# A change to a kernel

A Trainium2 kernel in raw Bass. Each change is traced through the code before it is run; then its result is given, and at the end why.

## The inputs

From the reference program:

~~~python
kernel_name = 'mk_adaln_d4_jaxref_r8_15a42c'
~~~

The reference program's inputs, by name, type and shape:

~~~text
L0_attn_x: float32 [16, 256, 256]
L0_attn_log_decay: float32 [16]
L0_attn_Wq: float32 [256, 256]
L0_attn_Wk: float32 [256, 256]
L0_attn_Wv: float32 [256, 256]
L0_attn_Wo: float32 [256, 256]
L0_attn_Wg1: float32 [256, 16]
L0_attn_Wg2: float32 [16, 256]
L0_attn_norm_w: float32 [256]
L0_ffn_lut: float32 [16]
L0_ffn_gate_idx: int32 [688, 256]
L0_ffn_up_idx: int32 [688, 256]
L0_ffn_down_idx: int32 [256, 688]
L0_c: float32 [16, 256]
L0_wmod: float32 [256, 1536]
L1_attn_Wq: float32 [256, 256]
L1_attn_Wk: float32 [256, 256]
L1_attn_Wv: float32 [256, 256]
L1_attn_Wo: float32 [256, 256]
L1_attn_lq1: float32 [8]
L1_attn_lk1: float32 [8]
L1_attn_lq2: float32 [8]
L1_attn_lk2: float32 [8]
L1_ffn_gate_w: float32 [8, 256]
L1_ffn_expert_w: float32 [8, 256, 256]
L1_ffn_expert_b: float32 [8, 256]
L1_c: float32 [16, 256]
L1_wmod: float32 [256, 1536]
L2_attn_B: float32 [128, 256]
L2_attn_C: float32 [256, 128]
L2_attn_D: float32 [256]
L2_ffn_weight: float32 [256, 256]
L2_ffn_lora_A: float32 [8, 16, 256]
L2_ffn_lora_B: float32 [8, 256, 16]
L2_ffn_router_w: float32 [8, 256]
L2_c: float32 [16, 256]
L2_wmod: float32 [256, 1536]
L3_attn_w_qkv: float32 [256, 768]
L3_attn_w_out: float32 [256, 256]
L3_attn_decay_param: float32 [16]
L3_ffn_select_weight: float32 [8, 256, 8]
L3_ffn_select_mean_diff: float32 [8, 256]
L3_ffn_imp_center: float32 [8]
L3_ffn_imp_slope: float32 [8]
L3_ffn_lora_update: float32 [8, 256, 8]
L3_ffn_lora_degen: float32 [8, 256, 8]
L3_ffn_bias_w: float32 [8, 256]
L3_ffn_debias_w: float32 [8, 256]
L3_c: float32 [16, 256]
L3_wmod: float32 [256, 1536]
~~~

## The kernel

This version passes the check below. Parts that the changes do not touch are left out, as marked.

~~~python
import math
from contextlib import ExitStack
import numpy as np
import concourse.bass as bass
from concourse import mybir
F32 = mybir.dt.float32
BF16 = mybir.dt.bfloat16
I32 = mybir.dt.int32
ALU = mybir.AluOpType
ACT = mybir.ActivationFunctionType
AX = mybir.AxisListType
P = 128
B = 16
T = 256
TT = T // P
D = 256
KH = D // P
LAYERS = 4
SECTIONS = 6
LN_EPS = 1e-5
HEADS = 16
HD = D // HEADS
INTER = 688
FT = -(-INTER // P)
LUT = 16
# ... lines 26 to 33 left out
class Idx:
    def __init__(self, reg, off):
        self.reg, self.off = reg, off
    def __add__(self, k):
        return Idx(self.reg, self.off + k)
    def __sub__(self, k):
        return Idx(self.reg, self.off - k)
    @property
    def n(self):
        return self.off if self.reg is None else self.reg + self.off
    @property
    def par(self):
        return self.off % 2
    @property
    def ok(self):
        return self.reg is not None or 0 <= self.off < B
class Sig:
    def __init__(self, sem, base, per):
        self.sem, self.base, self.per = sem, base, per
    def __call__(self, b, k=None):
        k = self.per if k is None else k
        if b.reg is None:
            v = self.base + self.per * b.off + k
            assert v > 0
            return self.sem, v
        return self.sem, b.reg * self.per + (self.base + self.per * b.off + k)
class Signals:
    def __init__(self, sig):
# ... lines 62 to 67 left out
        self.bias_ps, self.clip, self.den_ps, self.e, self.ed = \
            sig("bias_ps"), sig("clip"), sig("den_ps"), sig("e"), sig("ed")
# ... lines 70 to 83 left out
        self.parts, self.pick, self.picked, self.prob, self.pv = \
            sig("parts"), sig("pick"), sig("picked"), sig("prob"), sig("pv")
# ... lines 86 to 97 left out
def slots(eng, slot, first, steady, last):
    lo, hi = steady
    assert lo % 2 == 0 and hi % 2 == 0 and hi > lo
    for i in range(first, lo):
# ... lines 102 to 107 left out
def layout(**inputs):
# ... lines 109 to 113 left out
    out["c"] = np.ascontiguousarray(np.stack([two(a[f"L{i}_c"].T) for i in range(LAYERS)], 1))
    out["wmod"] = np.stack([a[f"L{i}_wmod"] for i in range(LAYERS)])
    ident = np.eye(P, dtype=f)
    out["ident"] = ident
# ... lines 118 to 136 left out
    out["l0_idx"] = np.concatenate([two(a["L0_ffn_gate_idx"].T).reshape(P, -1), two(a["L0_ffn_up_idx"].T).reshape(P, -1),
                                    down.reshape(P, -1)], 1)
    out["l0_lut"] = a["L0_ffn_lut"]
    out["iota"] = np.arange(16, dtype=f)
# ... lines 141 to 151 left out
    out["ident_b"] = ident.astype(bf)
# ... lines 153 to 175 left out
def build(nc, ins, y_out, first=0, last=8):
    ctx = ExitStack()
    with ctx:
        def sem(name):
            return ctx.enter_context(nc.semaphore(name))
        taken = {}
        def sb(name, shape, dt=F32, stack=ctx):
            taken[stack] = taken.get(stack, 0) + math.prod(shape[1:]) * (2 if dt == BF16 else 4)
            return stack.enter_context(nc.sbuf_tensor(name, shape, dt))
        common = ["stat_raw", "stat", "rstd_raw", "rstd", "xn", "xT", "h", "hfree", "y", "x"]
        per_phase = {
            "L0_attn": {"q_ps": 1, "k_ps": 1, "v_ps": 1, "q": 1, "k": 1, "v": 1, "kg": 1, "qdec": 1, "kdec": 1,
                        "gate_ps": 1, "state_ps": 1, "gate": 1, "state": 1, "score": 8, "prob": 8, "pv": 8, "oT": 1,
                        "otok_ps": 2, "u": 2, "sq": 1, "ms": 1, "rn_raw": 1, "rn": 1, "og": 1, "ogT_ps": 1, "ogT": 1,
                        "y_ps": 1, "pick": 1, "picked": 1},
# ... lines 191 to 199 left out
            "L3_attn": {"q_ps": 1, "k_ps": 1, "q": 1, "k": 1, "eq": 1, "ek": 1, "v": 1, "scan": 1, "sumk": 1,
                        "num": 1, "qs": 1, "den_ps": 1, "clip": 1, "rden": 1, "o": 1, "y_ps": 1},
# ... lines 202 to 210 left out
        for p in range(first, last):
# ... lines 212 to 215 left out
        def ga_loaded(pl, b):
            v = 16 * (B // 2) * pl + 16 * (b.off // 2 + 1)
            return ga_in[b.par], v if b.reg is None else b.reg * 8 + v
        x_in = [sem("x_in_first"), sem("x_in_rest")]
        const_in = sem("const_in")
        idx_in = sem("idx_in")
        wmod_in = [sem("wmod_in0"), sem("wmod_in1")]
        ga_scr = sem("ga_scratch")
        w_in = [sem(f"w_in_{p}") for p in range(8)]
        out_done = sem("out_done")
        mod_sems = {n: sem("mod_" + n) for n in ("silu", "rows_ps", "rows", "col_ps", "col", "sign", "clip", "both", "ga")}
        X = sb("X", [P, B, TT, D])
        ident = sb("ident", [P, P])
        cT = sb("cT", [P, LAYERS, KH, B])
        scT = sb("scT", [P, LAYERS, KH, B])
        modT = sb("modT", [P, 2 * LAYERS, 2, KH, B])
# ... lines 232 to 238 left out
        zero = sb("zero", [P, 1])
# ... lines 240 to 250 left out
        y_sb = [sb(f"y_sb{i}", [P, TT, D]) for i in range(2)]
        ga_dram = nc.dram_tensor("ga_dram", (2 * LAYERS, B, D), F32, kind="Internal").ap()
        PS = ctx.enter_context(nc.psum_tensor("PS", [P, 8, 512], F32))
        half_set = sem("half_set")
        kmask_in = [sem("kmask_in0"), sem("kmask_in1")]
        setup = {n: sem("set_" + n) for n in ("exp", "wo", "zero", "decay", "pads", "dexp", "dsum", "ddec",
# ... lines 257 to 259 left out
        work = ExitStack()
# ... lines 261 to 265 left out
        work = ExitStack()
# ... lines 267 to 272 left out
        work = ExitStack()
# ... lines 274 to 284 left out
        l3_mx, l3_ht, l3_oms = wbuf("l3_mx", [NS + E, T]), wbuf("l3_ht", [P, TT, D]), wbuf("l3_oms", [P, TT])
        l3_n, l3_z, l3_zz = sb("l3_n", [E, T], F32, work), sb("l3_z", [E, T], F32, work), sb("l3_zz", [NS + E, T], F32, work)
        l3_ez, l3_ee, l3_y1 = sb("l3_ez", [P, TT, E], F32, work), sb("l3_ee", [P, TT, E], F32, work), sb("l3_y1", [P, TT, D], F32, work)
        work.close()
        lut_w = sb("lut_w", [P, 2 * KH * INTER + FT * D])
        l2_dd_set = sem("l2_dd_set")
        ffn_size = max(taken[w] for w in taken if w is not ctx)
# ... lines 292 to 299 stand in the diff
        l2_b = sb("l2_b", [P, KH, P], F32, work)
        l2_c = sb("l2_c", [P, D], F32, work)
        l2_d = sb("l2_d", [P, KH], F32, work)
        l2_dd = sb("l2_dd", [P, KH, P], F32, work)
        l2_st = [sb(f"l2_st{i}", [P, T], F32, work) for i in range(2)]
        work.close()
        work = ExitStack()
        l0_pick = sb("l0_pick", [P, 2 * KH * INTER + FT * D], F32, work)
        l0_idx = sb("l0_idx", [P, 2 * KH * INTER + FT * D], I32, work)
        kmask = wbuf("l0_kmask", [P, 8, KH, T])
# ... lines 310 to 325 left out
        l0_lut = sb("l0_lut", [P, LUT], F32, work)
        iota = sb("iota", [P, LUT], F32, work)
        qT, kT = wbuf("l0_qT", [P, KH, T]), wbuf("l0_kT", [P, KH, T], 1)
        vpad = wbuf("l0_vpad", [P, TT, HEADS, 32])
# ... lines 330 to 337 left out
        work = ExitStack()
# ... lines 339 to 359 left out
        before = taken[work] - 4 * (3 * T + 2 * FT * T) + 9 * 1024
        work = ExitStack()
        sb("before", [P, before // 4], F32, work)
# ... lines 363 to 365 left out
        work = ExitStack()
# ... lines 367 to 381 left out
        def xb(b):
            return X[:, bass.ds(b.n, 1), :, :].rearrange("p a t d -> p (a t) d")
        def has(pl, b):
            return pl > 0 or b.ok
        def ln_stats(dve, pl, s, b):
            if pl == 0:
                if b.reg is None and b.off < 4:
                    dve.wait_ge(x_in[0], 16)
                else:
                    dve.wait_ge(x_in[1], 16)
# ... lines 392 to 401 left out
        def ln_rstd(pool, pl, s, b):
# ... lines 403 to 405 left out
            pool.tensor_tensor(rs[b.par][:, :], mv[b.par][:, :, 1], eps[:, 0:TT], ALU.add).then_inc(s.rstd_raw.sem, 1)
# ... lines 407 to 416 left out
        def ln_transpose(pe, pl, s, b):
# ... lines 418 to 420 left out
            for kh in range(KH):
                for t in range(TT):
                    last_ = pe.transpose(PS[:, 0, kh * T + t * P:kh * T + (t + 1) * P],
                                         xn[b.par][:, t, kh * P:(kh + 1) * P], ident[:, :])
            last_.then_inc(s.xT.sem, 1)
        def modulate(act, pl, s, b):
            sub = first + pl
# ... lines 428 to 430 left out
            for kh in range(KH):
                last_ = act.activation(hT[b.par][:, kh, :], PS[:, 0, kh * T:(kh + 1) * T], ACT.Identity,
                                       bias=modT[:, sub, 0, kh, bass.ds(b.n, 1)],
                                       scale=modT[:, sub, 1, kh, bass.ds(b.n, 1)])
            last_.then_inc(s.h.sem, 1)
        def gate_load(sp, pl, s, b):
            if has(pl, b - 2):
                sp.wait_ge(*s.y(b - 2))
            sp.dma_start(ga_sb[b.par][:, :], ga_dram[first + pl, bass.ds(b.n, 1), :].rearrange("a d -> (a d)")
                         .partition_broadcast(P)).then_inc(ga_in[b.par], 16)
        def gated(dve, pl, s, b, out_ps):
# ... lines 442 to 444 left out
            dve.tensor_tensor(y_sb[b.par][:, :, :], out_ps, ga_sb[b.par][:, :].unsqueeze(1).broadcast_to([P, TT, D]),
                              ALU.mult).then_inc(s.y.sem, 1)
        def add_to_x(pool, pl, s, b):
            pool.wait_ge(*s.y(b))
            pool.tensor_tensor(xb(b), xb(b), y_sb[b.par][:, :, :], ALU.add).then_inc(s.x.sem, 1)
        def psum_free(pe, pl):
            if pl > 0:
                pe.wait_ge(*sigs[pl - 1].y(Idx(None, B - 1)))
            elif first > 0:
                mod_done(pe)
        def memory_free(eng, pl):
            if pl > 0:
                if first + pl == 1:
                    eng.wait_ge(*sigs[pl - 1].x(Idx(None, B - 1)))
            elif first > 0:
                mod_done(eng)
        def mod_done(eng):
            eng.wait_ge(ga_scr, 16 * LAYERS)
            eng.wait_ge(mod_sems["col"], LAYERS)
        begun = {}
        depth = lambda step, pl: (2 if step in (ln_stats, ln_rstd) else 1) + (1 if first + pl == 2 else 0)
        def ahead(step, eng, pl, i, k):
            b = i + k
            if b.reg is not None or b.off < B:
                if b.ok and (b.reg is not None or b.off >= begun.get((step, pl), 0)):
                    step(eng, pl, sigs[pl], b)
            elif i.off < B and pl + 1 < len(sigs) and b.off - B < depth(step, pl + 1):
                step(eng, pl + 1, sigs[pl + 1], Idx(None, b.off - B))
                begun[step, pl + 1] = b.off - B + 1
        M = mod_sems
        def mod_tensor(pe):
            pe.wait_ge(const_in, 16 * n_const)
            pe.wait_ge(M["silu"], 1)
            for i in range(LAYERS):
                pe.wait_ge(wmod_in[i % 2], 16 * (i // 2 + 1))
                if i:
                    pe.wait_ge(M["rows"], i)
                for n in range(3):
                    for kh in range(KH):
                        last_ = pe.matmul(PS[0:B, 1 + n, :], scT[:, i, kh, :], wmod[i % 2][:, kh, n * 512:(n + 1) * 512],
                                          start=kh == 0, stop=kh == KH - 1)
                last_.then_inc(M["rows_ps"], 1)
                pe.wait_ge(M["rows"], i + 1)
                if i:
                    pe.wait_ge(M["col"], i)
                for sub in range(2):
                    for c in range(2):
# ... lines 492 to 508 stand in the diff
                dve.wait_ge(M["col_ps"], i + 1)
                cols = PS[:, 4, 0:8 * B].rearrange("p (s c k) -> p s c k", s=2, c=2)
# ... lines 511 to 533 stand in the diff
            return PS[0:rows, i, :]
        def kmask_ready(b):
            v = 16 * 8 * (b.off // 2 + 1)
            return kmask_in[b.par], v if b.reg is None else b.reg * 64 + v
        def l0a_tensor(pe, pl, s):
            psum_free(pe, pl)
            pe.wait_ge(w_in[0], 16 * len(weights[0]))
            pe.wait_ge(setup["wo"], 1)
            pe.wait_ge(setup["pads"], 1)
            def project(b):
                h = hT[b.par]
                pe.wait_ge(*s.h(b))
                if b.reg is not None or b.off >= 1:
# ... lines 547 to 563 left out
                for kh in range(KH):
                    last_ = pe.matmul(PS[0:HD, 2, D:D + T], l0_wg1[:, kh, :], h[:, kh, :], start=kh == 0, stop=kh == 1)
                last_.then_inc(s.hfree.sem, 1)
            def gate_state(b):
# ... lines 568 to 574 left out
                for m in range(KH):
                    last_ = pe.matmul(bank(2)[:, m * D:(m + 1) * D], kdec[b.par][:, m * P:(m + 1) * P],
                                      vpad[b.par][:, 0, 8 * m:8 * m + 8, :], start=True, stop=True)
                last_.then_inc(s.state_ps.sem, 1)
            def values(b, u):
# ... lines 580 to 583 left out
                o = PS[:, 6 + g // 2, (g % 2 * 2 + t) * P:(g % 2 * 2 + t + 1) * P]
# ... lines 585 to 588 left out
                for j in range(4):
                    last_ = pe.matmul(o[32 * j:32 * j + 32], vpad[b.par][:, t, 4 * g + j, :], prob[u % 4][:, j, :],
                                      start=t == 0, stop=True)
                last_.then_inc(s.pv.sem, 1)
            def by_token(b):
                pe.wait_ge(*s.oT(b))
                for t in range(TT):
                    for g in range(4):
                        last_ = pe.transpose(bank(3 + t)[:, g * P:(g + 1) * P], oT[:, g, t, :], ident[:, :])
                    last_.then_inc(s.otok_ps.sem, 1)
            def normed_T(b):
                pe.wait_ge(*s.og(b))
                for kh in range(KH):
                    for t in range(TT):
                        last_ = pe.transpose(bank(3)[:, kh * T + t * P:kh * T + (t + 1) * P],
                                             og_sb[:, t, kh * P:(kh + 1) * P], ident[:, :])
# ... lines 605 to 639 left out
            def t_scores(b, u):
# ... lines 641 to 649 left out
                for j in range(4):
                    h = 4 * g + j
                    last_ = pe.matmul(bank(3 + u % 3)[:, j * P:(j + 1) * P], kmask[b.par][:, h % 8, h // 8, t * P:(t + 1) * P],
# ... lines 653 to 655 left out
        def l0a_scalar(act, pl, s):
# ... lines 657 to 663 left out
            def slot(i):
                b = i
                if b.ok:
# ... lines 667 to 678 left out
                    act.activation(vpad[b.par][:, :, :, 0:HD].rearrange("p t h e -> p (t h) e"),
# ... lines 680 to 686 left out
                    act.activation(g1T[b.par][:, :], PS[0:HD, 2, D:D + T], ACT.Copy).then_inc(s.kg.sem, 1)
                if (i - 1).ok:
# ... lines 689 to 691 left out
                    act.activation(oT[:, :, :, :].rearrange("p g t c -> p (g t c)"), PS[:, 6:8, :].rearrange("p a n -> p (a n)"),
                                   ACT.Copy).then_inc(s.oT.sem, 1)
                if (i - 2).ok:
                    act.wait_ge(*s.ogT_ps(i - 2))
                    if (i - 3).ok:
                        act.wait_ge(*s.y_ps(i - 3))
                    act.activation(ogT_sb[:, :, :].rearrange("p k t -> p (k t)"), bank(3), ACT.Copy).then_inc(s.ogT.sem, 1)
                if b.ok:
                    act.wait_ge(*s.gate_ps(b))
                    act.activation(gate[b.par][:, :, :].rearrange("p t d -> p (t d)"), bank(1), ACT.Tanh, scale=0.5)\
# ... lines 702 to 714 stand in the diff
            last_.then_inc(setup["wo"], 1)
# ... lines 716 to 729 stand in the diff
                        dve.wait_ge(*s.otok_ps(b, t + 1))
                        if t == 0:
                            dve.wait_ge(*s.gate(b))
                            if (b - 1).ok:
                                dve.wait_ge(*s.sq(b - 1))
                        dve.scalar_tensor_tensor(u_sb[:, t, :].rearrange("p (h e) -> p h e", e=HD),
                                                 gate[b.par][:, t, :].rearrange("p (h e) -> p h e", e=HD), 1.0,
                                                 bank(3 + t).rearrange("p (h e) -> p h e", e=32)[:, :, 0:HD],
                                                 ALU.add, ALU.mult).then_inc(s.u.sem, 1)
# ... lines 739 to 756 left out
                if not (i - 1).ok and (i - 2).ok:
                    mean_square(i - 2)
                    norm(i - 2)
                ahead(ln_apply, dve, pl, i, 1)
                if i.ok:
                    dve.wait_ge(*s.state_ps(i))
# ... lines 763 to 768 stand in the diff
            def mean_square(b):
                dve.wait_ge(*s.sq(b))
                if (b - 1).ok:
                    dve.wait_ge(*s.rn(b - 1))
                dve.tensor_reduce(ms_sb[:, :], sq_sb[:, :, :].rearrange("p t (h e) -> p (t h) e", e=HD), AX.X, ALU.add)\
                   .then_inc(s.ms.sem, 1)
            def norm(b):
                dve.wait_ge(*s.rn(b))
                if (b - 1).ok:
                    dve.wait_ge(*s.ogT_ps(b - 1))
                dve.tensor_tensor(og_sb[:, :, :].rearrange("p t (h e) -> p (t h) e", e=HD),
                                  u_sb[:, :, :].rearrange("p t (h e) -> p (t h) e", e=HD),
                                  ms_sb[:, :].unsqueeze(2).broadcast_to([P, TT * HEADS, HD]), ALU.mult).then_inc(s.og.sem, 1)
# ... lines 782 to 788 stand in the diff
                ahead(ln_rstd, pool, pl, i, 2)
                if (i - 2).ok:
                    b = i - 2
                    pool.wait_ge(*s.u(b))
                    pool.tensor_tensor(sq_sb[:, :, :], u_sb[:, :, :], u_sb[:, :, :], ALU.mult).then_inc(s.sq.sem, 1)
                    pool.wait_ge(*s.ms(b))
                    pool.tensor_tensor(ms_sb[:, :], ms_sb[:, :], eps_sum[:, 0:TT * HEADS], ALU.add).then_inc(s.rn_raw.sem, 1)
# ... lines 796 to 805 left out
                if i.ok:
                    pool.wait_ge(*s.pick(i))
                    pool.tensor_tensor(lut_w[:, :], lut_w[:, :], l0_pick[:, :], ALU.add).then_inc(s.picked.sem, 1)
# ... lines 809 to 811 left out
        def l0a_sync(sp, pl, s, i):
            if i.ok:
                sp.wait_ge(*s.k(i))
                for r in range(8):
                    sp.dma_start(kmask[i.par][16 * r:16 * r + 16, r, :, :], kT[0][16 * r:16 * r + 16, :, :])\
                      .then_inc(kmask_in[i.par], 16)
        gate_w = lut_w[:, 0:KH * INTER].rearrange("p (k n) -> p k n", k=KH)
        up_w = lut_w[:, KH * INTER:2 * KH * INTER].rearrange("p (k n) -> p k n", k=KH)
        down_w = lut_w[:, 2 * KH * INTER:].rearrange("p (m d) -> p m d", m=FT)
        rows_of = lambda m: min(P, INTER - m * P)
        def l0f_tensor(pe, pl, s):
            psum_free(pe, pl)
            def slot(i):
                if i.ok:
                    pe.wait_ge(*s.h(i))
                    for m in range(FT):
# ... lines 828 to 832 left out
                        for n, w in enumerate((gate_w, up_w)):
                            for kh in range(KH):
                                last_ = pe.matmul(PS[0:r, 1 + m % 3, n * T:(n + 1) * T], w[:, kh, m * P:m * P + r],
# ... lines 836 to 858 left out
        def l0f_scalar(act, pl, s):
            memory_free(act, pl)
            def slot(i):
                if i.ok:
                    for m in range(FT):
# ... lines 864 to 869 left out
                        act.activation(act_sb[m % 3][0:r, :], PS[0:r, 1 + m % 3, 0:T], ACT.Silu).then_inc(s.gate.sem, 1)
# ... lines 871 to 875 left out
        def l0f_vector(dve, pl, s):
            memory_free(dve, pl)
            def slot(i):
# ... lines 879 to 881 left out
                if i.ok:
                    for m in range(FT):
# ... lines 884 to 887 left out
                        dve.tensor_tensor(hid[i.par][0:r, m, :], act_sb[m % 3][0:r, :], PS[0:r, 1 + m % 3, T:2 * T],
# ... lines 889 to 895 left out
        def l3a_tensor(pe, pl, s):
            psum_free(pe, pl)
            pe.wait_ge(w_in[6], 16 * len(weights[6]))
            def slot(i):
# ... lines 900 to 911 left out
                if (i - 1).ok:
                    b = i - 1
                    pe.wait_ge(*s.qs(b))
                    if (b - 1).ok:
                        pe.wait_ge(*s.clip(b - 1))
# ... lines 917 to 944 left out
        def l3a_vector(dve, pl, s):
            memory_free(dve, pl)
            def slot(i):
                ahead(ln_stats, dve, pl, i, 2)
                ahead(ln_apply, dve, pl, i, 1)
                if i.ok:
                    for n, done, ready in ((0, s.q, s.eq), (1, s.k, s.ek)):
# ... lines 952 to 955 left out
                        dve.scalar_tensor_tensor(l3_qk[n][:, :, :].rearrange("p k t -> p (k t)"), l3_e[n][:, :], 1.0, l3_r[n][:, :],
                                                 ALU.min, ALU.add).then_inc(done.sem, 1)
                    dve.wait_ge(*s.k(i))
                    for m in range(KH):
                        last_ = dve.tensor_tensor_scan(l3_sk[:, m, :], l3_dec[:, m:m + 1].broadcast_to([P, T]), l3_qk[1][:, m, :],
                                                       0.0, ALU.mult, ALU.add)
# ... lines 962 to 966 left out
                    for m in range(KH):
                        last_ = dve.tensor_tensor_scan(l3_skv[:, m, :], l3_dec[:, m:m + 1].broadcast_to([P, T]), l3_kv[:, m, :],
                                                       0.0, ALU.mult, ALU.add)
                    last_.then_inc(s.scan.sem, 1)
                if (i - 1).ok:
# ... lines 972 to 975 left out
                    dve.tensor_scalar(l3_den[:, :], bank(4), EPS_DEN, None, ALU.max).then_inc(s.clip.sem, 1)
                    dve.wait_ge(*s.clip(b))
# ... lines 978 to 983 left out
            dve.tensor_scalar(l3_dec[:, :], l3_dec[:, :], 1.0, None, ALU.add).then_inc(setup["dsum"], 1)
# ... lines 985 to 1012 left out
        def logit_bank(pl):
            return bank(7 if PHASES[first + pl] == "L2_ffn" else 5)
# ... lines 1015 to 1023 left out
        def first_of(dve, link, vals, top, one):
            link(dve.tensor_reduce(top, vals, AX.X, ALU.max))
            link(dve.tensor_tensor(rt_eq[:, :, :], vals, top.unsqueeze(2).broadcast_to([P, TT, E]), ALU.is_equal))
            link(dve.tensor_tensor(rt_eq[:, :, :], rt_eq[:, :, :], rank[:, :, :], ALU.mult))
            link(dve.tensor_reduce(rt_r[:, :], rt_eq[:, :, :], AX.X, ALU.max))
            link(dve.tensor_tensor(one, rank[:, :, :], rt_r[:, :].unsqueeze(2).broadcast_to([P, TT, E]), ALU.is_equal))
        def route(dve, pl, s, b):
            n = [0]
            def link(ins):
                n[0] += 1
                ins.then_inc(s.rt.sem, 1)
# ... lines 1035 to 1039 left out
            link(dve.scalar_tensor_tensor(rt_l[:, :, :], rt_o[:, 0], -BIG, rt_l[:, :, :], ALU.mult, ALU.add))
# ... lines 1041 to 1045 left out
            link(dve.tensor_scalar(rt_w[:, 0, :], rt_e[:, :], 1.0, None, ALU.add))
# ... lines 1047 to 1050 left out
            dve.tensor_tensor(rt_g[b.par][:, :, :], rt_o[:, 0], rt_o[:, 1], ALU.add).then_inc(s.g.sem, 1)
        def route_exp(act, pl, s, b):
            act.wait_ge(*s.ed(b))
            if PHASES[first + pl] == "L3_ffn":
# ... lines 1055 to 1057 left out
        def gates_T(pe, pl, s, b, bk):
# ... lines 1059 to 1061 left out
            for t in range(TT):
                last_ = pe.transpose(PS[0:E, bk, t * P:(t + 1) * P], rt_g[b.par][:, t, :], ident[:, :])
            last_.then_inc(s.gT_ps.sem, 1)
        def gates_T_copy(act, pl, s, b, bk):
            act.wait_ge(*s.gT_ps(b))
            act.activation(rt_gT[:, :], PS[0:E, bk, 0:T], ACT.Copy).then_inc(s.gT.sem, 1)
# ... lines 1068 to 1116 left out
        def l1f_vector(dve, pl, s):
            memory_free(dve, pl)
            dve.wait_ge(w_in[3], 16 * len(weights[3]))
            def slot(i):
                b = i
                ahead(ln_stats, dve, pl, i, 2)
                if b.ok:
                    n = 0
                    for q in range(4):
                        for e in range(2):
                            for t in range(TT):
# ... lines 1128 to 1138 left out
                                dve.scalar_tensor_tensor(l1_acc[b.par][:, t, :], bank(1 + (2 * q + t) % 4)[:, e * D:(e + 1) * D],
                                                         rt_g[b.par][:, t, x_:x_ + 1], l1_acc[b.par][:, t, :],
                                                         ALU.mult, ALU.add).then_inc(s.acc.sem, 1)
# ... lines 1142 to 1232 left out
        def l3f_tensor(pe, pl, s):
# ... lines 1234 to 1241 left out
            def slot(i):
# ... lines 1243 to 1262 left out
                if (i - 2).ok:
# ... lines 1264 to 1267 left out
                    pe.matmul(PS[0:NS + E, 7, 0:T], l3_e72[:, :], rt_gT[:, :], start=True, stop=True).then_inc(s.se_ps.sem, 1)
# ... lines 1269 to 1297 left out
        def l3f_scalar(act, pl, s):
            memory_free(act, pl)
            act.wait_ge(setup["f_set"], 1)
            def slot(i):
                if i.ok:
# ... lines 1303 to 1307 left out
                    act.activation(l3_sq[0:NS, :], PS[0:NS, 1, 0:T], ACT.Square, bias=l3_c1[:, 0:1]).then_inc(s.sq.sem, 1)
# ... lines 1309 to 1324 left out
        def l3f_vector(dve, pl, s):
# ... lines 1326 to 1337 left out
            dve.tensor_reduce(l3_md2[:, :], l3_mdsq[:, :], AX.X, ALU.add).then_inc(f, 1)
            dve.wait_ge(f, 2)
            dve.tensor_tensor(l3_c0[:, :], l3_c0[:, :], l3_tail[:, :], ALU.add).then_inc(setup["f_set"], 1)
            dve.wait_ge(setup["f_set"], 1)
            def slot(i):
                ahead(ln_apply, dve, pl, i, 1)
                if (i - 1).ok:
                    b = i - 1
                    dve.wait_ge(*s.hfree(b))
                    dve.tensor_scalar(l3_n[:, :], PS[0:E, 3, T:2 * T], l3_md2[:, 0:1], None, ALU.add).then_inc(s.zr.sem, 1)
# ... lines 1348 to 1350 left out
                    dve.tensor_tensor(l3_n[:, :], l3_n[:, :], PS[0:E, 3, 0:T], ALU.mult).then_inc(s.zr.sem, 1)
# ... lines 1352 to 1362 left out
                if (i - 2).ok:
# ... lines 1364 to 1367 left out
                    dve.tensor_tensor(l3_zz[:, :], PS[0:NS + E, 7, 0:T], l3_mx[b.par][:, :], ALU.mult).then_inc(s.zz.sem, 1)
                if (i - 1).ok:
                    b = i - 1
                    n = [0]
                    def link(ins):
                        n[0] += 1
                        ins.then_inc(s.tk.sem, 1)
# ... lines 1375 to 1379 left out
                    dve.tensor_scalar(l3_oms[b.par][:, :], rt_m[:, 0, :], -1.0, 1.0, ALU.mult, ALU.add).then_inc(s.oms.sem, 1)
                    dve.tensor_tensor(rt_g[b.par][:, :, :], rt_o[:, 0], rt_m[:, 0, :].unsqueeze(2).broadcast_to([P, TT, E]),
                                      ALU.mult).then_inc(s.g.sem, 1)
                if (i - 2).ok:
# ... lines 1384 to 1387 left out
                    for t in range(TT):
                        dve.scalar_tensor_tensor(l3_y1[:, t, :], l3_ht[b.par][:, t, :], l3_oms[b.par][:, t:t + 1],
                                                 bank(4)[:, t * D:(t + 1) * D], ALU.mult, ALU.add).then_inc(s.y1.sem, 1)
# ... lines 1391 to 1409 left out
        def l1a_tensor(pe, pl, s):
# ... lines 1411 to 1527 left out
            def normed_T(b):
# ... lines 1529 to 1531 left out
                for kh in range(KH):
                    for t in range(TT):
                        last_ = pe.transpose(bank(4)[:, kh * T + t * P:kh * T + (t + 1) * P],
                                             l1_og[:, t, kh * P:(kh + 1) * P], ident[:, :])
# ... lines 1536 to 1577 left out
        def l1a_scalar(act, pl, s):
# ... lines 1579 to 1581 left out
            def copy_maxT(b, half_):
# ... lines 1583 to 1585 left out
                act.activation(maxT[half_][:, :], PS[0:48, 1, :].bitcast(BF16)[:, 0:T], ACT.Copy).then_inc(s.mT.sem, 1)
# ... lines 1587 to 1636 left out
        def l1a_vector(dve, pl, s):
# ... lines 1638 to 1643 left out
            dve.tensor_reduce(lam[:, 0:2], lam_p[:, :, :], AX.X, ALU.add).then_inc(setup["a_dot"], 1)
# ... lines 1645 to 1648 left out
            def maxima(b, gg):
                for n in range(3):
# ... lines 1651 to 1656 left out
                    dve.tensor_reduce(to, src, AX.X, ALU.max, negate=True).then_inc(s.max.sem, 1)
# ... lines 1658 to 1667 left out
            def subtract(b):
                dve.wait_ge(*s.u(b))
                pair = l1_t[:, :, :, :].rearrange("p q (h two) e -> p (q h) two e", two=2)
                dve.scalar_tensor_tensor(l1_att[:, :, :], pair[:, :, 1, :], lam[:, 2:3], pair[:, :, 0, :], ALU.mult, ALU.add)\
                   .then_inc(s.att.sem, 1)
            def slot(i):
                ahead(ln_stats, dve, pl, i, 3)
                for k in range(8):
# ... lines 1676 to 1681 left out
                    if (i - 1).ok:
# ... lines 1683 to 1685 left out
                        if k == 5:
                            dve.wait_ge(*s.sq(b))
                            dve.tensor_reduce(l1_ms[:, :], l1_sq[:, :, :], AX.X, ALU.add).then_inc(s.ms.sem, 1)
# ... lines 1689 to 1708 left out
        def l1a_pool(pool, pl, s):
# ... lines 1710 to 1712 left out
            def split_qk(b):
# ... lines 1714 to 1717 left out
                pool.tensor_tensor(qk_parts[b.par][:, 1, :, :], qk_rest[:, :, :], zero[:, :].unsqueeze(1).broadcast_to([P, 2, KH * T]), ALU.add).then_inc(s.split.sem, 1)
# ... lines 1719 to 1721 left out
            def split_max(b, half_):
# ... lines 1723 to 1725 left out
                nil = zero[:, :].unsqueeze(1).unsqueeze(1).broadcast_to([P, TT, 2, 8])
# ... lines 1727 to 1731 left out
                pool.tensor_tensor(part(0), m, nil, ALU.add).then_inc(s.msplit.sem, 1)
# ... lines 1733 to 1735 left out
                pool.tensor_tensor(part(1), rest, nil, ALU.add).then_inc(s.msplit.sem, 1)
                pool.wait_ge(*s.msplit(b, 3 * half_ + 3))
                pool.tensor_tensor(part(2), rest, part(1), ALU.subtract).then_inc(s.mparts.sem, 1)
            def slot(i):
# ... lines 1740 to 1744 left out
                if (i - 1).ok:
# ... lines 1746 to 1749 left out
                    pool.tensor_tensor(l1_ms[:, :], l1_ms[:, :], eps_sum1[:, 0:TT * HEADS], ALU.add).then_inc(s.rn_raw.sem, 1)
# ... lines 1751 to 1764 left out
        def l1a_stack_sync(sp, pl, s, i):
            if i.reg is None and i.off == 0:
# ... lines 1767 to 1771 left out
            for pr in range(2):
# ... lines 1773 to 1779 left out
                sp.dma_start(QS[i.par][r0:r0 + 3, :, pr, :], ins["no_max"]).then_inc(stack_in[i.par], 16)
# ... lines 1781 to 1791 left out
        def l2a_tensor(pe, pl, s):
# ... lines 1793 to 1795 left out
            def slot(i):
                b = i
                if b.ok:
# ... lines 1799 to 1801 left out
                    for kh in range(KH):
                        last_ = pe.matmul(PS[:, 1, 0:T], l2_b[:, kh, :], hT[b.par][:, kh, :], start=kh == 0, stop=kh == 1)
                    last_.then_inc(s.state_ps.sem, 1)
                ahead(ln_transpose, pe, pl, i, 1)
                if b.ok:
# ... lines 1807 to 1809 left out
                    for t in range(TT):
                        o = PS[:, 2 + b.par, t * D:(t + 1) * D]
# ... lines 1812 to 1817 left out
        def l2a_scalar(act, pl, s):
            memory_free(act, pl)
            def slot(i):
                if i.ok:
# ... lines 1822 to 1824 left out
                    act.activation(l2_st[i.par][:, :], PS[:, 1, 0:T], ACT.Tanh).then_inc(s.state.sem, 1)
                ahead(modulate, act, pl, i, 1)
            slots(act, slot, -1, (2, 14), B - 1)
        def l2a_vector(dve, pl, s):
            memory_free(dve, pl)
            dve.wait_ge(w_in[4], 48)
            for kh in range(KH):
                last_ = dve.tensor_scalar(l2_dd[:, kh, :], ident[:, :], l2_d[:, kh:kh + 1], None, ALU.mult)
            last_.then_inc(l2_dd_set, 1)
            def slot(i):
                ahead(ln_stats, dve, pl, i, 2)
                ahead(ln_apply, dve, pl, i, 1)
                if i.ok:
                    dve.wait_ge(*s.hfree(i))
                    gated(dve, pl, s, i, PS[:, 2 + i.par, :].rearrange("p (t d) -> p t d", t=TT))
            slots(dve, slot, -2, (2, 14), B - 1)
        def plain_pool(pool, pl, s):
            memory_free(pool, pl)
            def slot(i):
# ... lines 1844 to 1846 left out
                if first + pl == 1 and i.reg is None and i.off == 0 and pl + 1 < len(sigs):
# ... lines 1848 to 1853 left out
        consts = [(ident[:, :], ins["ident"]), (rank[:, :, :], ins["rank"]), (cT[:, :, :, :], ins["c"])]
        n_const = len(consts)
        rows = lambda x: x.partition_broadcast(P)
        weights = {0: [(l0_w[n][:, :, :], ins["l0_w" + n]) for n in "qkvo"] + [
            (l0_wg1[:, :, :], ins["l0_wg1"]), (l0_wg2[:, :], ins["l0_wg2"]), (l0_ld[:, :], rows(ins["l0_ld"])),
            (l0_ld_col[:, :], ins["l0_ld_col"]), (l0_ld_row[:, :], rows(ins["l0_ld_row"])), (l0_nw[:, :], ins["l0_nw"]),
            (l0_age[:, :], ins["l0_age"]), (causal[:, :], ins["causal"]), (count[:, :], ins["count"]), (left[:, :], ins["left"]),
            (l0_own[:, :], ins["l0_own"].rearrange("p k d -> p (k d)")),
            (l0_lut[:, :], rows(ins["l0_lut"])), (iota[:, :], rows(ins["iota"]))],
            1: [],
            2: [(l1_w[n][:, :, :], ins["l1_w" + n]) for n in "qkvo"] + [
                (lam_v[:, :, :, :], rows(ins["lam_v"])), (ident_b[:, :], ins["ident_b"]), (later4[:, :, :], ins["later4"]),
                (earlier4[:, :, :], ins["earlier4"])],
            3: [(l1_we[:, :, :, :], ins["l1_we"]), (l1_gw[:, :, :], ins["l1_gw"]), (l1_eb[:, :], ins["l1_eb"])],
            5: [(l2_la[:, :, :], ins["l2_la"]), (l2_w[:, :, :], ins["l2_w"]), (l2_rw[:, :, :], ins["l2_rw"]),
                (l2_lb[:, :], ins["l2_lb"]), (l2_sel[:, :], ins["l2_sel"])],
            7: [(l3_sw[:, :, :], ins["l3_sw"]), (l3_up[:, :, :], ins["l3_up"]), (l3_md[:, :, :], ins["l3_md"]),
                (l3_db[:, :, :], ins["l3_db"]), (l3_mdr[:, :], ins["l3_mdr"]), (l3_cs[:, :], ins["l3_cs"]), (l3_dg[:, :], ins["l3_dg"]),
                (l3_blk[:, :], ins["l3_blk"]), (l3_own[:, :], ins["l3_own"]), (l3_e72[:, :], ins["l3_e72"]),
                (l3_tail[:, :], ins["l3_tail"]), (l3_one[:, :], ins["l3_one"])],
            6: [(l3_wqkv[:, :, :], ins["l3_wqkv"]), (l3_wo[:, :, :], ins["l3_wo"]), (l3_same[:, :], ins["l3_same"]),
                (l3_dec[:, :], ins["l3_dec"])],
            4: [(l2_b[:, :, :], ins["l2_b"]), (l2_c[:, :], ins["l2_c"]), (l2_d[:, :], ins["l2_d"])]}
        @block.sync
        def _(sp):
            for to, src in consts:
                sp.dma_start(to, src).then_inc(const_in, 16)
# ... lines 1881 to 1887 stand in the diff
            mod_sync(sp)
            if first:
                for to, src in weights[first]:
                    sp.dma_start(to, src).then_inc(w_in[first], 16)
            if first == 0:
                sp.dma_start(l0_idx[:, :], ins["l0_idx"]).then_inc(idx_in, 16)
            for p in range(first, last):
                pl = p - first
                if p == 0:
                    sp.wait_ge(setup["pads"], 1)
                def slot(i):
# ... lines 1899 to 1902 left out
                    if i.reg is None and i.off == 1 and pl + 1 < len(sigs):
# ... lines 1904 to 1914 left out
                    if p == last - 1 and (i - 2).ok:
                        o = i - 2
                        sp.wait_ge(*sigs[pl].x(o))
                        sp.dma_start(y_out[bass.ds(o.n, 1)].rearrange("a (t p) d -> p (a t) d", p=P), xb(o)).then_inc(out_done, 16)
                slots(sp, slot, -1 if p == 2 else 0, (4, 14), B - 1)
            for o in (Idx(None, B - 2), Idx(None, B - 1)):
                sp.wait_ge(*sigs[-1].x(o))
                sp.dma_start(y_out[bass.ds(o.n, 1)].rearrange("a (t p) d -> p (a t) d", p=P), xb(o)).then_inc(out_done, 16)
            sp.wait_ge(out_done, 16 * B)
        @block.gpsimd
        def _(pool):
            pool.memset(eps[:, :], LN_EPS)
            pool.memset(zero[:, :], 0.0)
# ... lines 1928 to 1933 stand in the diff
        @block.scalar
        def _(act):
            mod_scalar(act)
            act.wait_ge(M["col"], LAYERS)
            for p in range(first, last):
                scalar_of[p](act, p - first, sigs[p - first])
        @block.vector
        def _(dve):
            mod_vector(dve)
            for p in range(first, last):
                vector_of[p](dve, p - first, sigs[p - first])
        @block.tensor
        def _(pe):
            mod_tensor(pe)
            for p in range(first, last):
                tensor_of[p](pe, p - first, sigs[p - first])
def declare_and_build(nc, arrays, first=0, last=8):
    ins = {k[3:]: nc.dram_tensor(k, v.shape, mybir.dt.from_np(v.dtype), kind="ExternalInput").ap() for k, v in arrays.items()}
    out = nc.dram_tensor("y_out", (B, T, D), F32, kind="ExternalOutput").ap()
    build(nc, ins, out, first, last)
# ... lines 1954 to 1961 left out
~~~

## The check

Each version is built for the chip and then run in the instruction-level simulator with its race detector on. The run must end, and the outputs must be finite and agree with the reference within bounds. A version can fail by a data race, a semaphore race, a deadlock, NaN or inf, wrong values, a read of memory that it has not written, or a refusal by the build. The simulator fills memory that was never written with NaN and refuses most reads of bytes that still belong to an earlier tile.

## Change 1, to the kernel above

~~~diff
--- before.py
+++ after.py
@@ -292,8 +292,8 @@
         beyond = ffn_size - 4 * (2 * KH * INTER + FT * D)
         work = ExitStack()
         wmod = [sb(f"wmod{i}", [P, KH, SECTIONS * D], F32, work) for i in range(2)]
-        mrow = [sb(f"mrow{i}", [B, SECTIONS, D], F32, work) for i in range(2)]
-        gtmp = sb("gtmp", [B, 3, 2, D], F32, work)
+        mrow = sb("mrow", [B, SECTIONS, D], F32, work)
+        g_out = sb("g_out", [B, 2, D], F32, work)
         work.close()
         work = ExitStack()
         sb(f"beyond{len(taken)}", [P, beyond // 4], F32, work)
@@ -492,17 +492,17 @@
                         for kh in range(KH):
                             at = ((sub * 2 + c) * KH + kh) * B
                             last_ = pe.transpose(PS[:, 4, at:at + B],
-                                                 mrow[i % 2][:, 3 * sub + c, kh * P:(kh + 1) * P], ident[0:B, 0:B])
+                                                 mrow[:, 3 * sub + c, kh * P:(kh + 1) * P], ident[0:B, 0:B])
                 last_.then_inc(M["col_ps"], 1)
         def mod_scalar(act):
             act.wait_ge(const_in, 16 * n_const)
             act.activation(scT[:, :, :, :], cT[:, :, :, :], ACT.Silu).then_inc(M["silu"], 1)
             for i in range(LAYERS):
                 act.wait_ge(M["rows_ps"], i + 1)
-                if i >= 2:
-                    act.wait_ge(M["col_ps"], i - 1)
-                    act.wait_ge(M["both"], i - 1)
-                act.activation(mrow[i % 2][:, :, :].rearrange("p s d -> p (s d)"), PS[0:B, 1:4, :].rearrange("p a n -> p (a n)"),
+                if i:
+                    act.wait_ge(M["col_ps"], i)
+                    act.wait_ge(M["both"], i)
+                act.activation(mrow[:, :, :].rearrange("p s d -> p (s d)"), PS[0:B, 1:4, :].rearrange("p a n -> p (a n)"),
                                ACT.Copy).then_inc(M["rows"], 1)
         def mod_vector(dve):
             for i in range(LAYERS):
@@ -511,23 +511,28 @@
                 to = modT[:, 2 * i:2 * i + 2, :, :, :].rearrange("p s c k b -> p s c (k b)")
                 dve.tensor_copy(to[:, :, 0, :], cols[:, :, 0, :])
                 dve.tensor_scalar(to[:, :, 1, :], cols[:, :, 1, :], 1.0, None, ALU.add).then_inc(M["col"], 1)
-                g = mrow[i % 2][:, 2:SECTIONS:3, :]
+                g = mrow[:, 2:SECTIONS:3, :]
+                size, twice = y_sb[0][0:B], y_sb[1][0:B]
+                if i:
+                    dve.wait_ge(M["ga"], i)
+                dve.scalar_tensor_tensor(size, g, -1.0, g, ALU.mult, ALU.max).then_inc(M["sign"], 1)
+                dve.tensor_scalar(twice, g, 0.0, 2.0, ALU.is_ge, ALU.mult).then_inc(M["both"], 1)
+                dve.wait_ge(M["sign"], i + 1)
+                dve.tensor_scalar(size, size, 0.25, None, ALU.max).then_inc(M["clip"], 1)
+                dve.wait_ge(M["clip"], i + 1)
+                dve.wait_ge(M["both"], i + 1)
                 if i:
                     dve.wait_ge(ga_scr, 16 * i)
-                dve.scalar_tensor_tensor(gtmp[:, 0], g, -1.0, g, ALU.mult, ALU.max).then_inc(M["sign"], 1)
-                dve.tensor_scalar(gtmp[:, 1], g, 0.0, 2.0, ALU.is_ge, ALU.mult).then_inc(M["both"], 1)
-                dve.wait_ge(M["sign"], i + 1)
-                dve.tensor_scalar(gtmp[:, 0], gtmp[:, 0], 0.25, None, ALU.max).then_inc(M["clip"], 1)
-                dve.wait_ge(M["clip"], i + 1)
-                dve.wait_ge(M["both"], i + 1)
-                dve.scalar_tensor_tensor(gtmp[:, 2], gtmp[:, 1], -1.0, gtmp[:, 0], ALU.add, ALU.mult).then_inc(M["ga"], 1)
+                dve.scalar_tensor_tensor(g_out[:, :, :], twice, -1.0, size, ALU.add, ALU.mult).then_inc(M["ga"], 1)
         def mod_sync(sp):
             for i in range(LAYERS):
                 if i >= 2:
                     sp.wait_ge(M["rows_ps"], i - 1)
                     sp.dma_start(wmod[i % 2][:, :, :], ins["wmod"][i].rearrange("(k p) n -> p k n", p=P)).then_inc(wmod_in[i % 2], 16)
+                if i == 3:
+                    sp.dma_start(X[:, 4:B], ins["x"][4:B].rearrange("b t p d -> p b t d")).then_inc(x_in[1], 16)
                 sp.wait_ge(M["ga"], i + 1)
-                sp.dma_start(ga_dram[2 * i:2 * i + 2].rearrange("s b d -> b s d"), gtmp[:, 2]).then_inc(ga_scr, 16)
+                sp.dma_start(ga_dram[2 * i:2 * i + 2].rearrange("s b d -> b s d"), g_out[:, :, :]).then_inc(ga_scr, 16)
             sp.wait_ge(ga_scr, 16 * LAYERS)
         LOOP0 = (4, 14)
         def bank(i, rows=P):
@@ -702,13 +707,14 @@
                        .then_inc(s.gate.sem, 1)
                 ahead(modulate, act, pl, i, 1)
             slots(act, slot, -1, LOOP0, B + 1)
+        def l0a_pads(pool):
+            for i in range(2):
+                pool.memset(kmask[i][:, :, :, :], 0.0)
+                last_ = pool.memset(vpad[i][:, :, :, :], 0.0)
+            last_.then_inc(setup["pads"], 1)
+            pool.memset(lut_w[:, :], 0.0).then_inc(setup["zero"], 1)
         def l0a_vector(dve, pl, s):
             memory_free(dve, pl)
-            dve.wait_ge(ga_scr, 16 * LAYERS)
-            for i in range(2):
-                dve.memset(kmask[i][:, :, :, :], 0.0)
-                last_ = dve.memset(vpad[i][:, :, :, :], 0.0)
-            last_.then_inc(setup["pads"], 1)
             dve.wait_ge(w_in[0], 16 * len(weights[0]))
             for m in range(KH):
                 last_ = dve.tensor_scalar(l0_wo_n[:, m, :], l0_w["o"][:, m, :], l0_nw[:, m:m + 1], HD ** 0.5, ALU.mult, ALU.mult)
@@ -716,14 +722,17 @@
             dve.wait_ge(setup["exp"], 1)
             dve.tensor_tensor(l0_decay[:, :, :], l0_decay[:, :, :], causal[:, :].unsqueeze(1).broadcast_to([P, HEADS, P]),
                               ALU.mult).then_inc(setup["decay"], 1)
-            dve.wait_ge(idx_in, 16)
+            def pick(i):
+                if (i - 1).ok:
+                    dve.wait_ge(*s.picked(i - 1))
+                else:
+                    dve.wait_ge(idx_in, 16)
+                dve.tensor_scalar(l0_pick[:, :], l0_idx[:, :], iota[:, bass.ds(i.n, 1)], l0_lut[:, bass.ds(i.n, 1)],
+                                  ALU.is_equal, ALU.mult).then_inc(s.pick.sem, 1)
             def slot(i):
                 ahead(ln_stats, dve, pl, i, 2)
-                if i.ok:
-                    if (i - 1).ok:
-                        dve.wait_ge(*s.picked(i - 1))
-                    dve.tensor_scalar(l0_pick[:, :], l0_idx[:, :], iota[:, bass.ds(i.n, 1)], l0_lut[:, bass.ds(i.n, 1)],
-                                      ALU.is_equal, ALU.mult).then_inc(s.pick.sem, 1)
+                if i.ok and (i.reg is not None or i.off > 0):
+                    pick(i)
                 if (i - 2).ok:
                     b = i - 2
                     for t in range(TT):
@@ -763,6 +772,8 @@
                     if (i - 2).ok:
                         dve.wait_ge(*s.pv(i - 2))
                     dve.tensor_tensor(state[i.par][:, :], bank(2), l0_own[:, :], ALU.mult).then_inc(s.state.sem, 1)
+                if i.reg is None and i.off == 0:
+                    pick(i)
                 if (i - 2).ok:
                     dve.wait_ge(*s.y_ps(i - 2))
                     gated(dve, pl, s, i - 2, bank(4).rearrange("p (t d) -> p t d", t=TT))
@@ -782,7 +793,6 @@
             slots(dve, slot, -2, LOOP0, B + 1)
         def l0a_pool(pool, pl, s):
             memory_free(pool, pl)
-            pool.memset(lut_w[:, :], 0.0).then_inc(setup["zero"], 1)
             pool.wait_ge(setup["zero"], 1)
             pool.wait_ge(setup["exp"], 1)
             def slot(i):
@@ -1881,7 +1891,6 @@
             for i in range(2):
                 sp.dma_start(wmod[i][:, :, :], ins["wmod"][i].rearrange("(k p) n -> p k n", p=P)).then_inc(wmod_in[i], 16)
             sp.dma_start(X[:, 0:4], ins["x"][0:4].rearrange("b t p d -> p b t d")).then_inc(x_in[0], 16)
-            sp.dma_start(X[:, 4:B], ins["x"][4:B].rearrange("b t p d -> p b t d")).then_inc(x_in[1], 16)
             if first == 0:
                 for to, src in weights[first]:
                     sp.dma_start(to, src).then_inc(w_in[first], 16)
@@ -1928,6 +1937,8 @@
             pool.memset(eps_sum[:, :], 4 * HD * LN_EPS)
             pool.memset(eps_sum1[:, :], HD * LN_EPS)
             pool.memset(half[:, :], -0.5).then_inc(half_set, 1)
+            if first == 0:
+                l0a_pads(pool)
             pool.wait_ge(half_set, 1)
             for p in range(first, last):
                 pool_of.get(p, plain_pool)(pool, p - first, sigs[p - first])
~~~

### Trace

1. Hunks in order.
- H1: `mrow` becomes one buffer, 6144 B per partition. `gtmp` (6144 B) is replaced by `g_out` (2048 B).
- H2: the transposes read `mrow`. ScalarE waits `col_ps >= i` and `both >= i` before the copy into `mrow`.
- H3: `size` and `twice` live in `y_sb[0][0:B]` and `y_sb[1][0:B]`. A wait `ga >= i` is added, and the `ga_scr` wait moves before the `g_out` write. The load of `X[:, 4:B]` moves into `mod_sync` at i == 3.
- H4: the `kmask` and `vpad` memsets move to GpSimd in `l0a_pads`, with the `lut_w` memset. The wait `ga_scr >= 64` leaves VectorE.
- H5, H6: `pick` becomes a function. `pick(0)` moves later in slot 0 and carries the `idx_in` wait.
- H7: the `lut_w` memset leaves `l0a_pool`.
- H8: the early `X[:, 4:B]` load is removed.
- H9: GpSimd calls `l0a_pads` at its start, with no wait.

2. H2, single `mrow`. The readers at layer i are the transposes, which signal `col_ps` = i+1, and two VectorE instructions: `size` (signals `sign`) and `twice` (signals `both`). The copy of layer 1 waits `col_ps >= 1` and `both >= 1`; layer 3 waits for 3 and 3. Does `both` cover the `size` read? The `size` instruction is issued just before `twice` on the same engine, and the Trainium skill page "PSUM — Partial Sum Buffer" gives the VectorE queue as strict FIFO. Both only read `mrow`, so the `both` wait stands after both reads. VectorE reads `g` after `col_ps >= i+1`, and TensorE waited `rows >= i+1` before those transposes, so the write precedes the read.

3. Is there a wait cycle? Copy i needs `both` of layer i-1. That needs `col_ps >= i` and `ga >= i-1`, both from earlier layers. TensorE at layer i waits `rows >= i+1` and `col >= i`. SyncE at i = 2 waits `rows_ps >= 1`, loads `wmod[0]`, then waits `ga >= 3`. The `g_out` write at i = 1 waits `ga_scr >= 16`, which comes from the store SyncE issues after `ga >= 1`. Every wait points backwards, so there is no cycle.

4. H3, shapes and order. `y_sb[i][0:B]` is [16, 2, 256], `g` is sections 2 and 5, [16, 2, 256], and `g_out` is the same. All start at partition 0 in SBUF. The `size` and `twice` writes of layer i follow `ga >= i`, the completion of the instruction that read them at layer i-1. The clip waits `sign`; the product waits `clip` and `both`. The value is (twice − 1) × size, as before. The `g_out` write at i = 3 waits `ga_scr >= 48`. Only one store is in flight, since store i needs `ga >= i+1`, so 48 means three whole stores.

5. Later use of `y_sb`. `gated` writes `y_sb[0]` whole on VectorE in slot 2, many instructions after the last read at layer 3. The old wait `ga_scr >= 64` implied `ga >= 4` on VectorE and is gone. `gated` reads `ga_sb`, loaded by SyncE after `sp.wait_ge(ga_scr, 16 * LAYERS)`; its wait lies in lines 442 to 444, which are left out, while `ga_loaded` is defined for that purpose. `add_to_x` reads `y_sb` only after `s.y`.

6. The moved `X[:, 4:B]` load. It is issued once, and `x_in[1]` reaches 16 once. `ln_stats` waits `x_in[1] >= 16` for b ≥ 4 and in the loop. `mod_sync` is called unconditionally, and nothing in the modulation waits for `x_in[1]`. Closed.

7. H4, H9: which bytes do the pad memsets touch? The removed block held one wait, `ga_scr >= 64`, which kept the memsets after the whole modulation: the work stacks reuse the same addresses. The new memsets run at once, alongside the `wmod` loads, so `kmask`, `vpad` and `lut_w` must lie outside `wmod`, `mrow` and `g_out`. Let base be the address after `lut_w`, which is allocated on `ctx` before the modulation stack opens and so is clear of it.
- Modulation stack: `wmod` 2 × 2 × 1536 × 4 = 24576 B, `mrow` 6144, `g_out` 2048, total 32768. Before the change: 24576 + 12288 + 6144 = 43008.
- Layer 0 stack: `l0_pick` has 2·2·688 + 6·256 = 4288 elements, 17152 B. `l0_idx` follows, from 17152 to 34304. `kmask` starts at 34304 or later.
- Line 306 opens the stack directly with `l0_pick`, with no `beyond` pad.

34304 > 32768, so `kmask` clears `g_out` by 1536 B, and `vpad` is allocated after `kmask`. Under the old 43008 it overlapped, which explains the removed wait. `wbuf` itself is left out.

8. Who else lies in the first 32768 B? Of the layer 0 stack, `l0_pick` and `l0_idx`. The `l0_idx` load follows `mod_sync`, which ends with `ga_scr >= 64`; that implies the last product, the transposes and the matmuls of layer 3 are done. `l0_pick` covers 0 to 17152, inside `wmod` only. `pick(0)` waits `idx_in >= 16`, which follows that load. The reads of `wmod` are also behind `col_ps >= 4`, waited on VectorE. The layer 0 weights, loaded early in the passing version too, sit after `kmask`.

9. Are the pads complete before use? `setup["pads"]` is on the last `vpad` memset, the fourth of four memsets to disjoint buffers. The Trainium skill page "TensorE: Matmul & The Clock Gate" states GpSimd as strict FIFO per Q7 core, and each core serves its own 16 partitions of every memset. TensorE waits `pads >= 1`; SyncE waits it at p == 0 before the `kmask` loads. ScalarE writes `vpad` after projections from TensorE, which waited `pads`. Memsets into SBUF are legal on GpSimd. `setup["zero"]` is incremented once and waited in `l0a_pool` before the first add into `lut_w`.

10. Other things the removed wait covered on VectorE. `ln_stats(0)` waits `x_in[0]`. TensorE reuses banks 1 to 4 after `mod_tensor` as before; bank 4 is reached late, and `modulate` follows `col >= 4` on ScalarE. None of these rested on the VectorE wait for `ga_scr`.

11. H5, H6, `pick`. Slot 0 skips the early call and calls `pick(0)` after the state product; `(i - 1).ok` is false, so it waits `idx_in`. Slot 1 waits `picked(0)`. Inside the loop `i.reg` is set, so the early call runs and waits `picked(i-1)`. Slots 14 and 15 pick; 16 and 17 are not ok. The count stays 16. Could the later `pick(0)` block? `state_ps(0)` needs `kdec` and `vpad` of batch 0. GpSimd slot 0 runs `ln_rstd` for batch 2 before `pool.wait_ge(*s.pick(i))`, and the `rstd` of batches 0 and 1 come from earlier slots. Lines 796 to 805 of that slot are left out. `idx_in` depends only on `mod_sync`. No printed line makes `state_ps(0)` depend on `picked(0)`.

12. Weighing. No printed line gives a fault. Space shrinks. The riskiest new access is the unwaited `pool.memset(kmask[i]...)` during the modulation, closed by the allocation of `l0_pick` and `l0_idx` ahead of it: 34304 B against 32768 B. Next is the `size` read of `mrow`, ordered through `act.wait_ge(M["both"], i)`. The version is expected to pass; a data race is the likeliest failure otherwise.

Verdict before the run: it passes the check (chance of passing: 80 in 100).

### Result

The version passed the check.

## Why change 1 passed

A near version failed with a data race:

~~~text
RaceCondition: Single-core race (core 0)
WRITE(y_sb0) without proper synchronization with prior op READ(y_sb0) which is DVE instruction #6, but this WRITE is only synchronized with DVE instructions through #5.
Prior Instruction I-5024 : DVE TensorScalarPtr wait:S[mod_both]>=1 out=[dt.float32@g_out_set:[[512, 16], [1, 512]]] in=[dt.float32@y_sb1_set:[[512, 16], [1, 512]], -1, dt.float32@y_sb0_set:[[512, 16], [1, 512]]] op0=AluOpType.add reverse0=False op1=AluOpType.mult reverse1=False apply_transpose=False is_tensor_scalar_addr=False is_scalar_tensor_tensor=True is_tensor_tensor_scan=False negate_second_output=False  update:S[mod_ga]++1
[cut]
~~~

From that version to this one:

~~~diff
--- before.py
+++ after.py
@@ -514,4 +514,6 @@
                 g = mrow[:, 2:SECTIONS:3, :]
                 size, twice = y_sb[0][0:B], y_sb[1][0:B]
+                if i:
+                    dve.wait_ge(M["ga"], i)
                 dve.scalar_tensor_tensor(size, g, -1.0, g, ALU.mult, ALU.max).then_inc(M["sign"], 1)
                 dve.tensor_scalar(twice, g, 0.0, 2.0, ALU.is_ge, ALU.mult).then_inc(M["both"], 1)
@@ -721,8 +723,9 @@
             dve.tensor_tensor(l0_decay[:, :, :], l0_decay[:, :, :], causal[:, :].unsqueeze(1).broadcast_to([P, HEADS, P]),
                               ALU.mult).then_inc(setup["decay"], 1)
-            dve.wait_ge(idx_in, 16)
             def pick(i):
                 if (i - 1).ok:
                     dve.wait_ge(*s.picked(i - 1))
+                else:
+                    dve.wait_ge(idx_in, 16)
                 dve.tensor_scalar(l0_pick[:, :], l0_idx[:, :], iota[:, bass.ds(i.n, 1)], l0_lut[:, bass.ds(i.n, 1)],
                                   ALU.is_equal, ALU.mult).then_inc(s.pick.sem, 1)
~~~

The weakest place is the new use of `y_sb[0][0:B]` and `y_sb[1][0:B]` as `size` and `twice`, rewritten every layer on VectorE. The product into `g_out` reads both and increments `M["ga"]`. In the kernel before the change, `dve.wait_ge(ga_scr, 16 * i)` stood ahead of the rewrite and implied that completion, because SyncE issues each store only after `sp.wait_ge(M["ga"], i + 1)`. The change moves that wait down to the `g_out` write, so `dve.wait_ge(M["ga"], i)` now orders the rewrite.

The near version lacks that line. Its other difference, the place of `dve.wait_ge(idx_in, 16)`, comes after `mod_vector` on VectorE and does not order the `y_sb` rewrites. Its message names I-5024, the product that reads `y_sb0` and `y_sb1` and updates `mod_ga`, as DVE instruction #6: the sixth VectorE instruction of layer 0, after the copy, the add, `size`, `twice` and the clip. The racing write is not printed, but the count fixes it as the `size` write of layer 1. Its only new wait there is `col_ps >= 2`, and the earlier wait `clip >= 1` reaches #5 and no further. The next write of `y_sb0`, the clip of layer 1, waits `sign >= 2`, which lies past #6.

The rule comes from the message: on VectorE a write needs a wait or an explicit drain that covers an earlier read of the same bytes, and queue order does not count. The Trainium skill page "VectorE: DVE Perf Modes" measures stale data for a same-engine read after a write. It gives no measurement for a write after a read, so harm on the chip is not settled (not run).

The trace in hindsight. Step 4 decided it: it tied the `size` and `twice` rewrites to `ga >= i`, the wait whose absence raced in the near version.

Steps 2 and 9 leaned on a semaphore of a later instruction covering earlier instructions of the same engine. That differs from what the message refuses, a write after a read with no wait that reaches the read. The pass shows that the simulator accepted `both` as covering the `size` read. Step 5 rested on the left-out wait in `gated`, step 7 on the left-out `wbuf`, step 11 on left-out GpSimd lines; the pass settles these for the simulator only. Step 12 did not rank the `y_sb` rewrite among the riskiest accesses.

To carry over. When a wait is moved later in a VectorE loop body that rewrites a scratch buffer each trip, check which completions it implied, and check that the first rewrite still follows a wait that covers the previous trip's last reader.
